# A change to a kernel

A Trainium2 kernel in raw Bass. Each change is traced through the code before it is run; then its result is given, and at the end why.

## The inputs

From the reference program:

~~~python
kernel_name = 'mk_adaln_d1_jaxref_r8_3658cc'
_drawn_inputs = setup_inputs
def setup_inputs(seed: int=0):
    np.random.seed(seed)
    _w = jnp.asarray
    def _L0_attn_setup():
        import jax, jax.numpy as jnp
        import numpy as np
        N_HEAD = 16
        EPS = 1e-06
        def _linear_attention(q, k, v):
            B, H, D = (q.shape[1], q.shape[2], q.shape[3])
            def step(carry, qkv_t):
                S, z = carry
                qt, kt, vt = qkv_t
                S = S + kt[..., :, None] * vt[..., None, :]
                z = z + kt
                num = jnp.einsum('bhi,bhij->bhj', qt, S)
                den = jnp.sum(qt * z, axis=-1, keepdims=True)
                return ((S, z), num / (den + EPS))
            S0 = jnp.zeros((B, H, D, D), q.dtype)
            z0 = jnp.zeros((B, H, D), q.dtype)
            _, y = jax.lax.scan(step, (S0, z0), (q, k, v))
            return y
        key = jax.random.key(seed)
        k1, k2, k3 = jax.random.split(key, 3)
        B, T, C = (2, 256, 128)
        x = jax.random.normal(k1, (B, T, C), dtype=jnp.float32)
        w_attn = jax.random.normal(k2, (C, 3 * C), dtype=jnp.float32) * 0.02
        w_proj = jax.random.normal(k3, (C, C), dtype=jnp.float32) * 0.02
        return {'x': x, 'w_attn': w_attn, 'w_proj': w_proj}
    _L0_attn_in = _L0_attn_setup()
    def _L0_ffn_setup():
        import jax, jax.numpy as jnp
        import numpy as np
        D = 128
        H = 512
        E = 8
        B, N = (2, 256)
        key = jax.random.key(seed)
        ks = jax.random.split(key, 5)
        x = jax.random.normal(ks[0], (B, N, D), dtype=jnp.float32)
        W1 = jax.random.normal(ks[1], (E, D, H), dtype=jnp.float32) / np.sqrt(D)
        W2 = jax.random.normal(ks[2], (E, H, D), dtype=jnp.float32) / np.sqrt(H)
        Wg = jax.random.normal(ks[3], (D, E), dtype=jnp.float32) / np.sqrt(D)
        bg = jax.random.normal(ks[4], (E,), dtype=jnp.float32) * 0.01
        return {'x': x, 'W1': W1, 'W2': W2, 'Wg': Wg, 'bg': bg}
    _L0_ffn_in = _L0_ffn_setup()
    _L0_c = _w((lambda *s: np.random.randn(*s).astype(np.float32) * 0.05)(2, 128))
    _L0_wmod = _w((lambda *s: np.random.randn(*s).astype(np.float32) * 0.05)(128, 6 * 128) * 128 ** (-0.5))
    _d = {'L0_attn_x': _L0_attn_in['x'], 'L0_attn_w_attn': _L0_attn_in['w_attn'], 'L0_attn_w_proj': _L0_attn_in['w_proj'], 'L0_ffn_W1': _L0_ffn_in['W1'], 'L0_ffn_W2': _L0_ffn_in['W2'], 'L0_ffn_Wg': _L0_ffn_in['Wg'], 'L0_ffn_bg': _L0_ffn_in['bg'], 'L0_c': _L0_c, 'L0_wmod': _L0_wmod}
    _x0 = _d['L0_attn_x']
    _d['L0_attn_x'] = jax.random.normal(jax.random.fold_in(jax.random.key(seed), 1), (2, 2048, 128), dtype=_x0.dtype)
    del _x0
    return _d
def setup_inputs(seed=0):
    import zlib
    import numpy as np
    out = dict(_drawn_inputs(seed))
    spreads = {}
    factors = {'L0_attn_w_attn': 8.0, 'L0_attn_w_proj': 8.0, 'L0_ffn_bg': 3.051}
    for name, (base, spread) in spreads.items():
        noise = np.random.default_rng([zlib.crc32(name.encode()), seed]).standard_normal(out[name].shape)
        drawn = base * np.exp(spread * noise) if base else spread * noise
        out[name] = jnp.asarray(drawn.astype(out[name].dtype))
    for name, factor in factors.items():
        out[name] = (out[name] * factor).astype(out[name].dtype)
    return out
~~~

## The kernel

This version passes the check below. Parts that the changes do not touch are left out, as marked.

~~~python
from contextlib import ExitStack
import concourse.bass as bass
from concourse import mybir
F32 = mybir.dt.float32
I32 = mybir.dt.int32
ALU = mybir.AluOpType
ACT = mybir.ActivationFunctionType
AX = mybir.AxisListType
B, T, C = 2, 2048, 128
HEADS, HD = 16, 8
E, HID = 8, 512
P = 128
NT = B * T // P
GT = 4
HEAD, TAIL = slice(0, 2 * GT), slice(2 * GT, NT)
FIRST, LAST = 0, 1
G = NT // GT
L = 64
# ... lines 19 to 23 left out
QUADS = 4
# ... lines 25 to 29 left out
EARLY = GT * (G - 2) - (E - 1)
# ... lines 31 to 35 left out
def wait_ge(eng, sem, value):
    if not isinstance(value, int) or value > 0:
        eng.wait_ge(sem, value)
class Count:
    def __init__(self, eng, sem, before=0):
        self.eng, self.sem, self.before, self.n = eng, sem, before, 0
# ... lines 42 to 47 left out
def build(nc, x, w_attn, w_proj, w1, w2, wg, bg, c, wmod, out):
    sorted_rows = nc.dram_tensor("sorted_rows", ((E * EXPERT_TILES + 1) * P, ROW), F32, kind="Internal").ap()
    with ExitStack() as ctx:
        def sb(name, shape, dt=F32):
            return ctx.enter_context(nc.sbuf_tensor(name, shape, dt))
# ... lines 53 to 69 left out
        sa_col = sb("sa_col", [P, B])
        ca1_col = sb("ca1_col", [P, B])
        mod_bc = sb("mod_bc", [P, B, 4, C])
        gate_a = sb("gate_a", [P, B, 2, C])
        gate_s = sb("gate_s", [P, B, 2, C])
        ident = sb("ident", [P, P])
        ones = sb("ones", [P, P])
        zeros = sb("zeros", [P, ROW])
        upper = sb("upper", [P, P])
        block = sb("block", [P, P])
        block_b = sb("block_b", [P, B, 4 * HD])
        quad_head = sb("quad_head", [P, QUADS])
        causal = sb("causal", [P, 2, 2, L])
        iota_tok = sb("iota_tok", [1, E, NT])
        iota_tile = sb("iota_tile", [1, ROUNDS * RING, E])
        prefer = sb("prefer", [P, GT, E])
        stats = sb("stats", [P, NT, 6])
        mean = sb("mean", [P, NT])
        var = sb("var", [P, NT])
        diff = sb("diff", [P, NT])
        root = sb("root", [P, NT])
        rstd, shift = sb("rstd", [P, NT]), sb("shift", [P, NT])
        minus_half = sb("minus_half", [P, GT])
        stats2 = sb("stats2", [P, GT, 6])
# ... lines 94 to 102 left out
        k_t = [sb(f"k_t{n}", [P, GT * P]) for n in range(2)]
        k_q = [sb(f"k_q{n}", [P, QUADS, GT * P]) for n in range(2)]
        q_m = [sb(f"q_m{n}", [P, QUADS, GT * P]) for n in range(2)]
# ... lines 106 to 113 left out
        probs = sb("probs", [P, 2, B, QUADS, QUADS * L])
# ... lines 115 to 158 left out
        w1_cur = [k_q[0][:, n, :] for n in range(WBUFS)]
        w2_cur = [k_q[1][:, n, :].rearrange("p (k c) -> p k c", k=HC) for n in range(WBUFS)]
# ... lines 161 to 166 left out
        x_in = [sem(f"x_in{g}") for g in range(G)]
        c_in, wmod_in, wqkv_in, wproj_in, wgate_in, w1_in, w2_in = (
            sem(n) for n in ("c_in", "wmod_in", "wqkv_in", "wproj_in", "wgate_in", "w1_in", "w2_in"))
        consts, masks = sem("consts"), sem("masks")
        c_exp_done, c_ready, cols_mm, mod_mm, quad_ready, mod_out, gate_chain, gates_ready = (
            sem(n) for n in ("c_exp_done", "c_ready", "cols_mm", "mod_mm", "quad_ready", "mod_out", "gate_chain",
# ... lines 173 to 177 left out
        eq_ready, ek_ready, q_ready, k_ready, qm_ready = (
            sem(n) for n in ("eq_ready", "ek_ready", "q_ready", "k_ready", "qm_ready"))
        v_ready, kn_ready, kq_ready, qz_ready, inv_ready, inv_mm, rden_ready = (
            sem(n) for n in ("v_ready", "kn_ready", "kq_ready", "qz_ready", "inv_ready", "inv_mm", "rden_ready"))
# ... lines 182 to 184 left out
        var2_ready, guess2_ready, norm2_ready, centred, plain_ready = (
            sem(n) for n in ("var2_ready", "guess2_ready", "norm2_ready", "centred", "plain_ready"))
# ... lines 187 to 208 left out
        def _(sp):
# ... lines 210 to 212 left out
            for g in range(G):
# ... lines 214 to 217 left out
            def tile_of(n):
                return sp.value_load(t_row_i[0:1, n:n + 1] if isinstance(n, int) else t_row_i[0:1, bass.ds(n, 1)],
                                     min_val=0, max_val=E * EXPERT_TILES)
            def fetch(tile, row, there):
                sp.dma_start(row, sorted_v[bass.ds(tile, 1)].rearrange("o p c -> p (o c)")).then_inc(there, 16)
            def load(n, ring):
                tile = tile_of(n)
                if not isinstance(n, int) or n >= RING * OPEN:
# ... lines 226 to 228 left out
            sp.wait_ge(y_mm, 1 + 4 * (G - 1))
            sp.wait_ge(score_mm, 8 * (G - 1))
            for half in range(2):
                sp.wait_ge(scattered[half], 16 * (GT * (G // 2 - 1) + half))
            for n in range(RING):
                load(n, n)
            sp.wait_ge(y_mm, 1 + 4 * G)
# ... lines 236 to 245 left out
            with sp.Fori(OPEN, ROUNDS - 1) as k:
# ... lines 247 to 253 left out
        def _(pool):
# ... lines 255 to 263 left out
            bl = block[:].rearrange("p (h j) -> p h j", j=HD)
# ... lines 265 to 267 left out
            nc.gpsimd.affine_select(out=bl, in_=bl, compare_op=ALU.is_ge, fill=0.0, base=HD - 1,
                                    pattern=[[HD, HEADS], [0, HD]], channel_multiplier=-1).then_inc(masks, 1)
            chain.link(nc.gpsimd.memset(causal[:], 1.0))
            for half in range(2):
                for part in range(2):
                    at = L * half + 32 * part
                    rows = slice(at, at + 32)
                    last = nc.gpsimd.affine_select(out=causal[rows], in_=causal[rows], compare_op=ALU.is_ge, fill=0.0,
                                                   base=-32 * part, pattern=[[64 * part - 32, 2], [0, 2], [1, L]],
                                                   channel_multiplier=-1)
                    if part == 0:
                        chain.link(last)
                last.then_inc(masks, 1)
                pool.wait_ge(masks, 2 + half)
            for n in range(2):
                nc.gpsimd.memset(v_m[n][:], 0.0).then_inc(masks, 1)
            for n in range(2):
                nc.gpsimd.memset(k_q[n][:], 0.0).then_inc(masks, 1)
            for n in range(2):
                nc.gpsimd.memset(k_n[n][:], 0.0).then_inc(masks, 1)
# ... lines 288 to 293 left out
            nc.gpsimd.iota(iota_tok[:], pattern=[[0, E], [P, NT]], base=0, channel_multiplier=0,
                           allow_small_or_imprecise_dtypes=True).then_inc(masks, 1)
            nc.gpsimd.iota(iota_tile[:], pattern=[[1, ROUNDS * RING], [0, E]], base=0, channel_multiplier=0,
                           allow_small_or_imprecise_dtypes=True).then_inc(masks, 1)
            nc.gpsimd.iota(prefer[:], pattern=[[0, GT], [-1, E]], base=E, channel_multiplier=0,
                           allow_small_or_imprecise_dtypes=True).then_inc(masks, 1)
            nc.gpsimd.iota(counts[:], pattern=[[REGION, E], [0, GT + 1]], base=0, channel_multiplier=0,
                           allow_small_or_imprecise_dtypes=True).then_inc(masks, 1)
            nc.gpsimd.iota(region[:], pattern=[[REGION, E]], base=0, channel_multiplier=0,
                           allow_small_or_imprecise_dtypes=True).then_inc(masks, 1)
# ... lines 304 to 308 left out
            nc.gpsimd.memset(carry[:, :, 0:1], 0.0).then_inc(masks, 1)
            gates = Count(pool, gate_chain)
            pool.wait_ge(var_ready, 2)
            nc.gpsimd.tensor_tensor(root[:, TAIL], var[:, TAIL], minus_half[:, 0:1].broadcast_to([P, NT - 2 * GT]), ALU.pow
                                    ).then_inc(root_ready, 1)
            pool.wait_ge(probs_ready, 2)
            for b in range(B):
                g_in = mod_bc[:, b, 0:4:3, :]
                gates.link(nc.gpsimd.tensor_scalar(gate_s[:, b], g_in, 0.0, None, ALU.is_ge))
                gates.link(nc.gpsimd.tensor_scalar(gate_s[:, b], gate_s[:, b], 2.0, -1.0, ALU.mult, ALU.add))
                gates.link(nc.gpsimd.tensor_tensor(gate_a[:, b], gate_s[:, b], g_in, ALU.mult))
                gates.link(nc.gpsimd.tensor_scalar(gate_a[:, b], gate_a[:, b], MOD_MIN, None, ALU.max))
                gates.link(nc.gpsimd.tensor_tensor(g_in, gate_a[:, b], gate_s[:, b], ALU.mult))
            pool.wait_ge(wproj_in, 16)
            for b in range(B):
                last = nc.gpsimd.tensor_tensor(wproj_b[:, b], wproj[:], mod_bc[:, b, 0], ALU.mult)
# ... lines 325 to 327 left out
            for n in range(2):
                nc.gpsimd.tensor_copy(row_buf[n][:, :, 2 * C:3 * C].rearrange("p (b s) c -> p b s c", b=B),
                                      mod_bc[:, :, 3, :].unsqueeze(2).broadcast_to([P, B, 2, C])
# ... lines 331 to 334 left out
            def route_norm(r, par):
                ready = r + 1 if isinstance(r, int) else pool.to_reg(r + 1)
                x1, h2 = row_buf[par][:, :, C:2 * C], row_buf[par][:, :, 0:C]
                pool.wait_ge(masks, 2)
                pool.wait_ge(norm2_ready, ready)
                nc.gpsimd.tensor_tensor(h2, x1, mean2[:].unsqueeze(2).broadcast_to([P, GT, C]), ALU.subtract
                                        ).then_inc(centred, 1)
                pool.wait_ge(masks, 2)
                pool.wait_ge(centred, ready)
                nc.gpsimd.tensor_tensor(h2, h2, rstd2[:].unsqueeze(2).broadcast_to([P, GT, C]), ALU.mult
                                        ).then_inc(plain_ready, 1)
            def route_scatter(r, par):
                there = r + 1 if isinstance(r, int) else pool.to_reg(r + 1)
                pool.wait_ge(gate_rows, 2)
                pool.wait_ge(slots_ready, there)
                for t in range(GT):
# ... lines 351 to 363 stand in the diff
            route_scatter(G - 2, 0)
            def rows_out(n, ring):
                ready = n + 1 if isinstance(n, int) else pool.to_reg(n + 1)
                pool.wait_ge(gate_rows, 2)
                pool.wait_ge(yrow_ready, ready)
                pool.indirect_dma_start(out_rows, bass.IndirectOffsetOnAxis(ap=slot_token[ring][:], axis=0),
                                        y_row[ring], None, bounds_check=B * T - 1, oob_is_err=False
                                        ).then_inc(row_out[ring], 16)
            for n in range(RING * OPEN):
                if n == SCATTER_AT:
                    route_scatter(G - 1, 1)
                rows_out(n, n % RING)
            with pool.Fori(OPEN, ROUNDS - 1) as k:
# ... lines 377 to 381 left out
        def _(act):
# ... lines 383 to 389 left out
            def front_norm(f):
                if not isinstance(f, int) or f:
                    if isinstance(f, int) and f == 2:
# ... lines 393 to 399 left out
            def front_ht(f):
                act.wait_ge(xt_mm, f + 1)
                for b in range(B):
                    cols = slice(2 * P * b, 2 * P * b + 2 * P)
# ... lines 404 to 406 left out
            def front_exp(f, chain):
# ... lines 408 to 413 left out
                act.wait_ge(k_ready, f)
                nc.scalar.activation(exp_k[:], relu_k[:], ACT.Exp, scale=-1.0).then_inc(ek_ready, 1)
            def masked_q(f, par):
                act.wait_ge(q_ready, f + 1)
                for a in range(QUADS):
                    last = nc.scalar.activation(q_m[par][:, a, :], q_t[par][:], ACT.Copy, scale=quad_head[:, a:a + 1])
                last.then_inc(qm_ready, 1)
            def front_v(f, par):
                act.wait_ge(v_mm, f + 1)
                nc.scalar.activation(v_n[par][:], F0[:].rearrange("p (n c) -> p n c", n=CHUNKS), ACT.Copy)
                for half in range(2):
                    rows = slice(L * half, L * half + L)
                    for a in range(2):
                        at = HD * (2 * half + a)
                        last = nc.scalar.activation(
                            v_m[par][rows, :, a, :].rearrange("p n (q r) -> p n q r", q=QUADS)[:, :, :, at:at + HD],
# ... lines 430 to 435 stand in the diff
                    last = nc.scalar.activation(k_q[par][rows, q, :], k_t[par][rows, :], ACT.Copy)
                last.then_inc(kq_ready, 1)
            def front_kn(f, par):
                act.wait_ge(kt_mm, f + 1)
                for half in range(2):
                    rows = slice(L * half, L * half + L)
                    last = nc.scalar.activation(
                        k_n[par][rows].rearrange("p n (q h r) -> p n q h r", q=QUADS, h=2)[:, :, :, half, :],
                        F1[rows].rearrange("p (n q r) -> p n q r", n=CHUNKS, q=QUADS), ACT.Copy)
                last.then_inc(kn_ready, 1)
            def front_rden(f, par):
                act.wait_ge(inv_mm, f + 1)
                nc.scalar.activation(rden[par][:], F2[:], ACT.Copy).then_inc(rden_ready, 1)
            def route_turned(r):
                act.wait_ge(h2t_mm, r + 1)
                nc.scalar.activation(h2_t[:], F0[:], ACT.Copy).then_inc(h2t_ready, 1)
            def step(g, par, chain, front=True, norm=True, route=True):
                f, fpar = g + 1, 1 - par
                if front:
# ... lines 455 to 467 stand in the diff
            act.wait_ge(norm_ready, 1)
            front_norm(0)
            front_ht(0)
            act.wait_ge(quad_ready, 1)
            front_exp(0, chain)
# ... lines 473 to 478 stand in the diff
            step(0, 0, chain, route=False)
            before = chain.n
            with act.Fori(0, G // 2 - 2) as k:
                step(2 * k + 1, 1, Count(act, act_chain, before + 4 * k))
                step(2 * k + 2, 0, Count(act, act_chain, before + 4 * k + 2))
            chain.n = before + 2 * (G - 4)
            step(G - 3, 1, chain)
            step(G - 2, 0, chain, norm=False)
            step(G - 1, 1, None, front=False, norm=False)
# ... lines 488 to 501 left out
            def load_code(codes, k):
                return act.value_load(codes[0:1, k:k + 1] if isinstance(k, int) else codes[0:1, bass.ds(k, 1)],
                                      min_val=0, max_val=E ** RING - 1)
            act.wait_ge(w1_in, 16)
            act.wait_ge(score_mm, 8 * (G - 1))
# ... lines 507 to 512 left out
            for n in range(RING * OPEN):
                hidden(n, n % 2)
                if n == TURN_AT + 1:
                    route_turned(G - 1)
# ... lines 517 to 538 left out
            with act.Fori(OPEN, ROUNDS - 1) as k:
# ... lines 540 to 542 left out
        def _(dve):
            V = nc.vector
            chain = Count(dve, dve_chain)
            def spread(st, mean, diff, var, chain):
# ... lines 547 to 549 left out
                V.tensor_scalar(mean, mean, 0.5, None, ALU.mult)
                V.tensor_scalar(var, var, 1.0 / C, EPS, ALU.mult, ALU.add)
                chain.link(V.tensor_tensor(diff, diff, diff, ALU.mult))
                return V.scalar_tensor_tensor(out=var, in0=diff, scalar=0.25, in1=var, op0=ALU.mult, op1=ALU.add)
            def newton(rstd, guess, tmp, var, chain):
                chain.link(V.tensor_tensor(tmp, guess, guess, ALU.mult))
                chain.link(V.tensor_tensor(tmp, tmp, var, ALU.mult))
                chain.link(V.tensor_scalar(tmp, tmp, -0.5, 1.5, ALU.mult, ALU.add))
                return V.tensor_tensor(rstd, guess, tmp, ALU.mult)
# ... lines 559 to 566 left out
            def first_rstd(tiles):
                chain.link(newton(rstd[:, tiles], root[:, tiles], diff[:, tiles], var[:, tiles], chain))
                V.scalar_tensor_tensor(out=shift[:, tiles], in0=mean[:, tiles], scalar=-1.0, in1=rstd[:, tiles],
                                       op0=ALU.mult, op1=ALU.mult).then_inc(norm_ready, 1)
# ... lines 571 to 573 left out
            chain.link(V.tensor_tensor(c_silu[:], c_col[:], c_exp[:], ALU.mult))
            dve.wait_ge(consts, 2)
            for b in range(B):
                last = V.tensor_scalar(c_bc[:, b, :], ones[:], c_silu[:, b:b + 1], None, ALU.mult)
# ... lines 578 to 581 left out
            V.tensor_scalar(ca1_col[:], F1[:, B:2 * B], 1.0, None, ALU.add)
            V.tensor_copy(bg_bc[:], F2[:, 0:E])
            dve.wait_ge(root_ready, 1)
            chain.link(V.reciprocal(root[:, HEAD], root[:, HEAD]))
            first_rstd(HEAD)
            dve.wait_ge(masks, 1)
            chain.link(V.tensor_reduce(quad_head[:], block[:].rearrange("p (q a j) -> p a q j", q=QUADS, a=QUADS
                                                                       )[:, :, :, 0], AX.X, ALU.add))
            for b in range(B):
                last = V.tensor_copy(block_b[:, b].rearrange("p (a j) -> p a j", j=HD),
                                     quad_head[:].unsqueeze(2).broadcast_to([P, QUADS, HD]))
            last.then_inc(quad_ready, 1)
            V.memset(den[:, 0:1], 0.0).then_inc(y_ready, 2)
            V.memset(den[:, 1:2], 0.0).then_inc(x1_ready, 1)
            first_spread(range(2, G), TAIL)
            dve.wait_ge(mod_mm, 1)
            for b in range(B):
                last = V.tensor_copy(mod_bc[:, b].rearrange("p k c -> p (k c)"), [S0, S1][b][:])
                last.then_inc(probs_ready, 1)
            dve.wait_ge(masks, 3)
            def front_elu_q(f, par):
                dve.wait_ge(eq_ready, f + 1)
                V.scalar_tensor_tensor(out=q_t[par][:], in0=F1[:], scalar=0.0, in1=exp_q[:], op0=ALU.max,
                                       op1=ALU.add).then_inc(q_ready, 1)
            def front_elu_k(f, par):
                dve.wait_ge(ek_ready, f + 1)
                V.scalar_tensor_tensor(out=k_t[par][:], in0=F2[:], scalar=0.0, in1=exp_k[:], op0=ALU.max,
                                       op1=ALU.add).then_inc(k_ready, 1)
            def first_z_and_rden(chain):
                dve.wait_ge(k_ready, 1)
                for b in range(B):
                    cols = slice(2 * P * b, 2 * P * b + 2 * P)
                    last = V.tensor_tensor_scan(z_t[0][:, cols], ones[:, 0:1].broadcast_to([P, 2 * P]),
                                                k_t[0][:, cols], 0.0, ALU.mult, ALU.add)
                chain.link(last)
                V.tensor_tensor(qz[:], z_t[0][:], q_t[0][:], ALU.mult).then_inc(qz_ready, 1)
                rden_and_slots(0, 0, 0, chain, True, False)
            def core_probs(g, s, b, part):
                wait_ge(dve, y_mm, 4 * g + 2 * s - 1)
                dve.wait_ge(score_mm, 8 * g + 4 * s + 2 * b + part + 1)
                V.tensor_tensor(probs[:, s, b, 2 * part:2 * part + 2, :],
                                score_bank[part][:].rearrange("p (q t) -> p q t", q=2),
                                causal[:].rearrange("p n a t -> p (n a t)").unsqueeze(1).broadcast_to(
                                    [P, 2, QUADS * L]), ALU.mult).then_inc(probs_ready, 1)
            def core_state(g, u):
                dve.wait_ge(kv_mm, 4 * g + u + 1)
                V.tensor_tensor(state[:, u % 2].rearrange("p b (h r) -> p b h r", h=2),
                                ST[:, 0:B * 2 * HD].rearrange("p (b r) -> p b r", r=2 * HD).unsqueeze(2).broadcast_to(
                                    [P, B, 2, 2 * HD]),
                                block_b[:].rearrange("p b (h r) -> p b h r", h=2), ALU.mult
                                ).then_inc(state_ready, 1)
            def core_y(g, par, u):
# ... lines 634 to 638 left out
                V.tensor_tensor(y_n[:, s, :, L * half:L * half + L],
                                y_bank[half][:, 0:2 * L].rearrange("p (b t) -> p b t", b=B), r,
                                ALU.mult).then_inc(y_ready, 1)
            def core_x1(g, par, turn):
                if par:
                    dve.wait_ge(scattered[1], 16 * GT * turn + 16)
                elif not isinstance(g, int) or g:
                    dve.wait_ge(scattered[0], 16 * GT * turn)
                if not isinstance(g, int) or g:
# ... lines 648 to 651 left out
            def route_stats(r, par, chain):
# ... lines 653 to 655 left out
                if not isinstance(r, int) or r:
                    dve.wait_ge(plain_ready, r)
# ... lines 658 to 662 left out
            def route_modulate(r, par, chain, norm=False):
                if norm:
                    for t in range(GT):
                        last = V.tensor_scalar(row_buf[par][:, t, 0:C], row_buf[par][:, t, C:2 * C],
                                               mean2[:, t:t + 1], rstd2[:, t:t + 1], ALU.subtract, ALU.mult)
                    chain.link(last)
                else:
                    dve.wait_ge(plain_ready, r + 1)
                h2 = row_buf[par][:, :, 0:C].rearrange("p (b s) c -> p b s c", b=B)
                chain.link(V.tensor_tensor(h2, h2, mod_bc[:, :, 2, :].unsqueeze(2).broadcast_to([P, B, 2, C]),
                                           ALU.mult))
                V.tensor_tensor(h2, h2, mod_bc[:, :, 1, :].unsqueeze(2).broadcast_to([P, B, 2, C]),
                                ALU.add).then_inc(h2_ready, 1)
            def z_and_argmax(f, par, r, chain, front, route):
                def scan(b):
                    return V.tensor_tensor_scan(z_t[par][:, 2 * P * b:2 * P * b + 2 * P],
                                                ones[:, 0:1].broadcast_to([P, 2 * P]),
                                                k_t[par][:, 2 * P * b:2 * P * b + 2 * P],
                                                z_t[1 - par][:, 2 * P * b + 2 * P - 1:2 * P * b + 2 * P],
                                                ALU.mult, ALU.add)
                if route:
                    dve.wait_ge(logit_mm, r + 1)
                    a = V.tensor_tensor(logit[:], LOGIT.rearrange("p (n e) -> p n e", e=E),
                                        bg_bc[:].unsqueeze(1).broadcast_to([P, GT, E]), ALU.add)
                if front:
                    dve.wait_ge(k_ready, f + 1)
                chain.link(a if route else None, scan(0) if front else None)
                if route:
                    a = V.tensor_reduce(best[:], logit[:], AX.X, ALU.max)
                chain.link(a if route else None, scan(1) if front else None)
                if route:
                    a = V.tensor_tensor(logit[:], logit[:], best[:].unsqueeze(2).broadcast_to([P, GT, E]), ALU.is_ge)
                if front:
                    V.tensor_tensor(qz[:], z_t[par][:], q_t[par][:], ALU.mult).then_inc(qz_ready, 1)
                if route:
                    chain.link(a)
                    chain.link(V.tensor_tensor(logit[:], logit[:], prefer[:], ALU.mult))
                    chain.link(V.tensor_reduce(best[:], logit[:], AX.X, ALU.max))
                    V.tensor_tensor(onehot[:], logit[:], best[:].unsqueeze(2).broadcast_to([P, GT, E]),
                                    ALU.is_equal).then_inc(onehot_ready, 1)
            def rden_and_slots(f, r, par, chain, front, route):
                if front:
                    dve.wait_ge(den_mm, f + 1)
                    b = V.tensor_scalar(den[:], F2[:, 0:GT * HEADS], DEN_EPS, None, ALU.add)
                if route:
                    dve.wait_ge(rank_mm, r + 1)
                    a = V.tensor_copy(counts[:, :, 1:GT + 1], TOTAL.rearrange("p (n e) -> p e n", e=E))
                chain.link(a if route else None, b if front else None)
                if front:
                    b = V.reciprocal(den_inv[:], den[:])
                if route:
                    a = V.tensor_tensor_scan(place[:].rearrange("p e n -> p (e n)"),
                                             carry[:].rearrange("p e n -> p (e n)"),
                                             counts[:].rearrange("p e n -> p (e n)"), 0.0, ALU.mult, ALU.add)
                chain.link(a if route else None, b if front else None)
                if route and isinstance(r, int) and r == G - 1:
                    V.tensor_copy(tail_i[:], place[0:1, :, GT]).then_inc(tails_ready, 1)
                if route:
                    a = V.tensor_tensor(pick_row[:], RANK.rearrange("p (n e) -> p n e", e=E),
                                        place[:, :, 0:GT].rearrange("p e n -> p n e"), ALU.add)
                if front:
                    V.tensor_copy(qz[:].rearrange("p (n j) -> p n j", j=HD),
                                  den_inv[:].unsqueeze(2).broadcast_to([P, GT * HEADS, HD])).then_inc(inv_ready, 1)
                if route:
                    chain.link(a)
                    a = V.tensor_tensor(pick_row[:], pick_row[:], onehot[:], ALU.mult)
                    V.tensor_copy(counts[:, :, 0:1], place[:, :, GT:GT + 1])
                    chain.link(a)
                    chain.link(V.tensor_reduce(slot_f[:], pick_row[:], AX.X, ALU.add))
                    V.tensor_copy(slot_i[par][:], slot_f[:]).then_inc(slots_ready, 1)
            LINKS = 3 + 3 + 1 + 7 + 7
            def step(g, par, turn, chain, front=True, route=True):
                f, fpar = g + 1, 1 - par
                n = chain.n
                core_probs(g, 0, 1, LAST)
                if route:
                    route_stats(g - 1, 1 - par, chain)
                core_y(g, par, 0)
                if not front:
                    early_full(chain)
                    core_state(g, 2)
                    core_probs(g, 1, 0, FIRST)
                if route:
                    route_newton(g - 1, chain)
                if front:
                    front_elu_q(f, fpar)
                    front_elu_k(f, fpar)
                    core_state(g, 2)
                    core_probs(g, 1, 0, FIRST)
                core_probs(g, 1, 0, LAST)
                core_y(g, par, 1)
                if route:
                    route_modulate(g - 1, 1 - par, chain)
                core_probs(g, 1, 1, FIRST)
                if not front:
                    early_table(chain)
                core_probs(g, 1, 1, LAST)
                core_state(g, 3)
                z_and_argmax(f, fpar, g - 1, chain, front, route)
                core_y(g, par, 2)
                if front:
                    core_state(g, 4)
                    core_probs(f, 0, 0, FIRST)
                rden_and_slots(f, g - 1, 1 - par, chain, front, route)
                if front:
                    core_probs(f, 0, 0, LAST)
                core_y(g, par, 3)
                if front:
                    core_state(f, 1)
                    core_probs(f, 0, 1, FIRST)
                else:
                    first_w2()
                core_x1(g, par, turn)
                if front and route:
                    assert chain.n - n == LINKS, chain.n - n
# ... lines 778 to 787 left out
            step(0, 0, 0, chain, route=False)
            dve.wait_ge(masks, 15)
            dve.wait_ge(gates_ready, 1)
            before = chain.n
            with dve.Fori(0, G // 2 - 1) as k:
                step(2 * k + 1, 1, k, Count(dve, dve_chain, before + 2 * LINKS * k))
                step(2 * k + 2, 0, k + 1, Count(dve, dve_chain, before + 2 * LINKS * k + LINKS))
            chain.n = before + LINKS * (G - 2)
            def early_full(chain):
                chain.link(V.scalar_tensor_tensor(out=cnt[:], in0=place[0:1, :, GT], scalar=-float(P), in1=region[:],
                                                  op0=ALU.add, op1=ALU.subtract))
                chain.link(V.tensor_tensor(r_cmp[:], cnt[:].unsqueeze(2).broadcast_to([1, E, NT]), iota_tok[:],
                                           ALU.is_ge))
                chain.link(V.tensor_reduce(full_e[:], r_cmp[:], AX.X, ALU.add))
                V.tensor_scalar(tiles_e[:], full_e[:], -1.0, float(EXPERT_TILES), ALU.mult, ALU.add)
                chain.link(V.tensor_tensor_scan(full_cum[:], ones[0:1, 0:1].broadcast_to([1, E]), full_e[:], 0.0,
                                                ALU.mult, ALU.add))
            def early_table(chain):
                n = OPEN * RING
                chain.link(V.tensor_tensor(t_cmp[:, 0:n], full_cum[:].unsqueeze(1).broadcast_to([1, n, E]),
                                           iota_tile[:, 0:n], ALU.is_le))
                a = V.tensor_tensor(t_skip[:, 0:n], t_cmp[:, 0:n], tiles_e[:].unsqueeze(1).broadcast_to([1, n, E]),
                                    ALU.mult)
                chain.link(a, V.tensor_reduce(t_exp[:, 0:n], t_cmp[:, 0:n], AX.X, ALU.add))
                a = V.tensor_reduce(t_row[:, 0:n], t_skip[:, 0:n], AX.X, ALU.add)
                chain.link(a, V.tensor_tensor(
                    digits[:, 0:n].rearrange("o (k r) -> o k r", r=RING),
                    t_exp[:, 0:n].rearrange("o (k r) -> o k r", r=RING),
                    eights[:].unsqueeze(1).broadcast_to([1, OPEN, RING]), ALU.mult))
                V.tensor_tensor(t_row_i[:, 0:EARLY], t_row[:, 0:EARLY], iota_tile[:, 0:EARLY, 0], ALU.add
                                ).then_inc(early_rows, 1)
                chain.link(V.tensor_reduce(code[:, 0:OPEN], digits[:, 0:n].rearrange("o (k r) -> o k r", r=RING), AX.X,
# ... lines 820 to 827 left out
            def late_rest(chain):
                chain.link(V.tensor_tensor(cnt[:], place[0:1, :, GT], region[:], ALU.subtract))
                chain.link(V.tensor_tensor(r_cmp[:], cnt[:].unsqueeze(2).broadcast_to([1, E, NT]), iota_tok[:],
                                           ALU.is_gt))
                chain.link(V.tensor_reduce(tiles_e[:], r_cmp[:], AX.X, ALU.add))
# ... lines 833 to 835 left out
                chain.link(V.tensor_tensor_scan(tiles_cum[:], ones[0:1, 0:1].broadcast_to([1, E]), tiles_e[:],
                                                float(EARLY), ALU.mult, ALU.add))
            def late_table(chain):
                k = OPEN - 1
                n, rounds = slice(RING * k, RING * ROUNDS), ROUNDS - k
                tiles = RING * rounds
                chain.link(V.tensor_tensor(t_cmp[:, n], tiles_cum[:].unsqueeze(1).broadcast_to([1, tiles, E]),
                                           iota_tile[:, n], ALU.is_le))
                a = V.tensor_tensor(t_skip[:, n], t_cmp[:, n], done_step[:].unsqueeze(1).broadcast_to([1, tiles, E]),
                                    ALU.mult)
                chain.link(a, V.tensor_reduce(t_exp[:, n], t_cmp[:, n], AX.X, ALU.add))
                a = V.tensor_reduce(t_row[:, n], t_skip[:, n], AX.X, ALU.add)
# ... lines 848 to 850 left out
                chain.link(a, V.tensor_tensor(
                    digits[:, n].rearrange("o (k r) -> o k r", r=RING),
                    t_exp[:, n].rearrange("o (k r) -> o k r", r=RING),
                    eights[:].unsqueeze(1).broadcast_to([1, rounds, RING]), ALU.mult))
                late = slice(EARLY, RING * ROUNDS)
                V.tensor_scalar(t_row_i[:, late], t_row[:, late], float(E * EXPERT_TILES), None, ALU.min
                                ).then_inc(rows_ready, 1)
                chain.link(V.tensor_reduce(code[:, k:ROUNDS], digits[:, n].rearrange("o (k r) -> o k r", r=RING), AX.X,
                                           ALU.add))
                V.tensor_copy(t_code[:, k:ROUNDS], code[:, k:ROUNDS]).then_inc(codes_ready, 1)
            def load_code(codes, k):
                return dve.value_load(codes[0:1, k:k + 1] if isinstance(k, int) else codes[0:1, bass.ds(k, 1)],
# ... lines 863 to 867 left out
            def finish(n, par, ring, bank, k):
                if isinstance(n, int) and RING <= n < RING * OPEN:
                    row = own_row[n - RING]
                    dve.wait_ge(own_in[n - RING], 16)
                else:
                    row = slot_row[ring]
                    dve.wait_ge(row_in[ring], 16 if isinstance(n, int) and n < RING else 16 * k + 16 - 16 * (OPEN - 1))
# ... lines 875 to 877 left out
                V.tensor_tensor(y_gated[par], down_bank[bank][:, 0:C], row[:, 2 * C:3 * C], ALU.mult
# ... lines 879 to 892 left out
            step(G - 1, 1, G // 2 - 1, chain, front=False)
            route_stats(G - 1, 1, chain)
# ... lines 895 to 897 left out
            route_newton(G - 1, chain)
            early_slot(0)
            dve.wait_ge(norm2_ready, G)
            route_modulate(G - 1, 1, chain, norm=True)
            for n in range(1, LOGITS_AT):
                early_slot(n)
            z_and_argmax(G, 0, G - 1, chain, False, True)
            for n in range(LOGITS_AT, RANK_AT):
                early_slot(n)
            rden_and_slots(G, G - 1, 1, chain, False, True)
# ... lines 908 to 927 left out
            with dve.Fori(OPEN + 1, ROUNDS - 1) as k:
# ... lines 929 to 931 left out
        def _(pe):
# ... lines 933 to 948 left out
            def front_x(f):
                pe.wait_ge(xhat_ready, f + 1)
                pe.wait_ge(v_ready, f)
                if not isinstance(f, int) or f >= 1:
# ... lines 953 to 956 left out
            def token_rows(n, half):
                if n % 2 == 0:
                    return [(slice(L * half, L * half + L), slice(n * L, n * L + L))]
                return [(slice(L * half + 32 - 32 * part, L * half + 64 - 32 * part),
                         slice(n * L + 32 * part, n * L + 32 * part + 32)) for part in range(2)]
            def front_qkv(f):
# ... lines 963 to 967 left out
                wv = wqkv[:, 2 * C:3 * C].rearrange("p (q h r) -> p q h r", q=QUADS, h=2)
                for n in range(CHUNKS):
                    for half in range(2):
                        for rows, at in token_rows(n, half):
                            last = mm(F0[rows, n * L:(n + 1) * L], h_t[:, at], wv[:, :, half, :], start=True, stop=True)
                last.then_inc(v_mm, 1)
            def front_kt(f, par):
                pe.wait_ge(k_ready, f + 1)
                eye = ident[:].rearrange("p (q h r) -> p q h r", q=QUADS, h=2)
                for n in range(CHUNKS):
                    for half in range(2):
                        for rows, at in token_rows(n, half):
                            last = mm(F1[rows, n * L:(n + 1) * L], k_t[par][:, at], eye[:, :, half, :],
                                      start=True, stop=True)
                last.then_inc(kt_mm, 1)
            def front_den(f):
                pe.wait_ge(qz_ready, f + 1)
                for t in range(GT):
                    for j in range(4):
                        rows = slice(32 * j, 32 * j + 32)
                        last = mm(F2[rows, HEADS * t:HEADS * t + HEADS], qz[:, t * P + 32 * j:t * P + 32 * j + 32],
                                  block[:].rearrange("p (h j) -> p h j", j=HD)[:, :, 0], start=True, stop=True)
                last.then_inc(den_mm, 1)
            def front_inv(f):
                pe.wait_ge(inv_ready, f + 1)
                for t in range(GT):
                    last = nc.tensor.transpose(F2[:, t * P:(t + 1) * P], qz[:, t * P:(t + 1) * P], ident[:])
                last.then_inc(inv_mm, 1)
            def core_scores(g, par, s, b, part):
                t = 2 * b + s
                if s == 0 and b == 0 and part == 0:
                    pe.wait_ge(qm_ready, g + 1)
                    pe.wait_ge(kq_ready, g + 1)
                pe.wait_ge(probs_ready, 8 * g + 4 * s + 2 * b + part + 1)
                for q in range(2 * part, 2 * part + 2):
                    for n in range(2):
                        tok = t * P + n * L
                        out_of = score_bank[part][:, 256 * (q % 2) + 128 * n:256 * (q % 2) + 128 * n + 128].rearrange(
                            "p (a t) -> p a t", a=2)
                        for keys in (1 - n, n):
                            for half in range(2):
                                at = L * half + 32 * (keys ^ n)
                                last = mm(out_of[at:at + 32, :, 32 * keys:L],
                                          k_q[par][:, q, tok + 32 * keys:tok + 32 * keys + 32],
# ... lines 1012 to 1014 left out
            def core_across(g, par, u):
# ... lines 1016 to 1021 left out
                for b in range(B):
                    n = 2 * (2 * b + s) + half
                    for q in range(QUADS):
                        last = mm(ST[32 * q:32 * q + 32, 2 * HD * b:2 * HD * (b + 1)],
                                  k_n[par][:, n, 32 * q:32 * q + 32], v_n[par][:, n, 2 * HD * q:2 * HD * (q + 1)],
                                  start=False, stop=True, skip_group_check=True)
                last.then_inc(kv_mm, 1)
                for b in range(B):
                    tok = (2 * b + s) * P + half * L
                    for q in range(QUADS):
                        rows = slice(32 * q, 32 * q + 32)
                        mm(y_bank[half][rows, b * L:b * L + L], state[rows, half, b, :], q_t[par][rows, tok:tok + L],
                           start=(b == 0), stop=False, skip_group_check=True)
# ... lines 1035 to 1041 stand in the diff
                    for a in range(2):
                        for q in range(QUADS):
                            last = mm(y_bank[half][32 * q:32 * q + 32, b * L:b * L + L],
                                      v_m[par][:, 2 * (2 * b + s) + half, a, 32 * q:32 * q + 32],
                                      probs[:, s, b, q, (2 * half + a) * L:(2 * half + a + 1) * L], start=False,
                                      stop=(a == 1), skip_group_check=True)
                last.then_inc(y_mm, 1)
            def core_proj(g, front, route):
                if route:
                    pe.wait_ge(slots_ready, g)
                elif front:
# ... lines 1053 to 1058 left out
            def route_turn(r, par, front=False):
                pe.wait_ge(h2_ready, r + 1)
                if front:
# ... lines 1062 to 1065 left out
            def route_logits(r):
                pe.wait_ge(h2t_ready, r + 1)
                for t in range(GT):
                    for j in range(4):
                        rows = slice(32 * j, 32 * j + 32)
                        last = mm(LOGIT[rows, t * E:(t + 1) * E], h2_t[:, t * P + 32 * j:t * P + 32 * j + 32], wg_sb[:],
                                  start=True, stop=True)
                last.then_inc(logit_mm, 1)
            def route_rank(r):
                pe.wait_ge(onehot_ready, r + 1)
                hot = onehot[:].rearrange("p n e -> p (n e)")
                for out_of, table in ((RANK, upper), (TOTAL, ones)):
                    for j in range(4):
                        rows = slice(32 * j, 32 * j + 32)
                        last = mm(out_of[rows], table[:, rows], hot, start=True, stop=True)
                last.then_inc(rank_mm, 1)
            def step(g, par, front=True, route=True):
                f, fpar = g + 1, 1 - par
                core_scores(g, par, 0, 1, LAST)
                if front:
                    front_x(f)
                core_within(g, par, 0)
                if front:
                    front_qkv(f)
                core_across(g, par, 1)
                core_scores(g, par, 1, 0, FIRST)
                core_scores(g, par, 1, 0, LAST)
                core_within(g, par, 1)
                if front:
                    front_kt(f, fpar)
                core_across(g, par, 2)
                core_scores(g, par, 1, 1, FIRST)
                if route:
                    route_turn(g - 1, 1 - par, front)
                core_scores(g, par, 1, 1, LAST)
                if route:
                    route_logits(g - 1)
                core_within(g, par, 2)
                core_across(g, par, 3)
                if front:
                    core_scores(f, fpar, 0, 0, FIRST)
                    front_den(f)
                if route:
                    route_rank(g - 1)
                core_within(g, par, 3)
                if front:
                    core_scores(f, fpar, 0, 0, LAST)
                    core_across(f, fpar, 0)
                    core_scores(f, fpar, 0, 1, FIRST)
                    front_inv(f)
                core_proj(g, front, route)
            front_x(0)
            pe.wait_ge(wqkv_in, 16)
            front_qkv(0)
            front_kt(0, 0)
            front_den(0)
            front_inv(0)
            core_scores(0, 0, 0, 0, FIRST)
            core_scores(0, 0, 0, 0, LAST)
            core_across(0, 0, 0)
# ... lines 1126 to 1134 stand in the diff
                    row = own_row[n - RING]
                    pe.wait_ge(own_in[n - RING], 16)
                else:
                    row = slot_row[ring]
                    pe.wait_ge(row_in[ring], 16 if isinstance(n, int) and n < RING else 16 * k + 16 - 16 * (OPEN - 1))
                wait_ge(pe, col_ready, n - 1)
                nc.tensor.transpose(turn_bank[ring % 2][:, 0:P], row[:, 0:C], ident[:]).then_inc(row_mm, 1)
            def expert_up(n, par, wbuf):
# ... lines 1143 to 1157 left out
            pe.wait_ge(rden_ready, G)
# ... lines 1159 to 1161 left out
            for n in range(RING * OPEN):
                if n == LOGITS_AT:
                    route_logits(G - 1)
                if n == RANK_AT:
                    route_rank(G - 1)
                expert_turn(n + 2, (n + 2) % RING, (n + 2) // RING)
                expert_up(n + 1, (n + 1) % 2, (n + 1) % WBUFS)
                if n == TURN_AT:
                    route_turn(G - 1, 1)
# ... lines 1171 to 1180 left out
            with pe.Fori(OPEN, ROUNDS - 1) as k:
# ... lines 1182 to 1204 left out
~~~

## The check

Each version is built for the chip and then run in the instruction-level simulator with its race detector on. The run must end, and the outputs must be finite and agree with the reference within bounds. A version can fail by a data race, a semaphore race, a deadlock, NaN or inf, wrong values, a read of memory that it has not written, or a refusal by the build. The simulator fills memory that was never written with NaN and refuses most reads of bytes that still belong to an earlier tile.

## Change 1, to the kernel above

~~~diff
--- before.py
+++ after.py
@@ -351,13 +351,23 @@
                     pool.indirect_dma_start(sorted_rows,
                                             bass.IndirectOffsetOnAxis(ap=slot_i[par][:, t:t + 1], axis=0),
                                             row_buf[par][:, t, :], None).then_inc(scattered[par], 16)
+            def front_kq(f, par):
+                there = f + 1 if isinstance(f, int) else pool.to_reg(f + 1)
+                pool.wait_ge(masks, 7)
+                pool.wait_ge(plain_ready, there - 2 if isinstance(f, int) else pool.to_reg(f - 1))
+                pool.wait_ge(k_ready, there)
+                for q in range(QUADS):
+                    rows = slice(32 * q, 32 * q + 32)
+                    last = nc.gpsimd.tensor_copy(k_q[par][rows, q, :], k_t[par][rows, :])
+                last.then_inc(kq_ready, 1)
+                pool.wait_ge(kq_ready, there)
             def route(r, par):
                 route_root(r)
                 route_norm(r, par)
+                front_kq(r + 2, par)
                 route_scatter(r, par)
-            with pool.Fori(0, G // 2 - 1) as k:
-                route(2 * k, 0)
-                route(2 * k + 1, 1)
+            for r in range(G - 2):
+                route(r, r % 2)
             route_root(G - 2)
             route_norm(G - 2, 0)
             route_root(G - 1)
@@ -430,6 +440,7 @@
                             F0[rows].rearrange("p (n q a j) -> p n q a j", n=CHUNKS, q=QUADS, a=2)[:, :, :, a, :],
                             ACT.Copy)
                 last.then_inc(v_ready, 1)
+            def first_kq(f, par):
                 act.wait_ge(k_ready, f + 1)
                 for q in range(QUADS):
                     rows = slice(32 * q, 32 * q + 32)
@@ -455,13 +466,16 @@
                     front_ht(f)
                     front_exp(f, chain)
                     front_v(f, fpar)
+                    if not route:
+                        first_kq(f, fpar)
+                if route:
+                    route_turned(g - 1)
+                if front:
+                    masked_q(f, fpar)
                     front_kn(f, fpar)
                 if norm:
                     front_norm(f + 1)
-                if route:
-                    route_turned(g - 1)
-                if front:
-                    masked_q(f, fpar)
+                if front:
                     front_rden(f, fpar)
             act.wait_ge(var_ready, 1)
             nc.scalar.activation(root[:, HEAD], var[:, HEAD], ACT.Sqrt).then_inc(root_ready, 1)
@@ -473,6 +487,7 @@
             act.wait_ge(masks, 9)
             masked_q(0, 0)
             front_v(0, 0)
+            first_kq(0, 0)
             front_norm(1)
             front_kn(0, 0)
             front_rden(0, 0)
@@ -1035,7 +1050,6 @@
             def core_within(g, par, u):
                 s, half = u // 2, u % 2
                 masked = 2 + 8 * g + 4 * s + 4
-                masked = masked if isinstance(masked, int) else pe.to_reg(masked)
                 pe.wait_ge(masks, 5)
                 pe.wait_ge(probs_ready, masked)
                 for b in range(B):
@@ -1126,9 +1140,8 @@
             core_scores(0, 0, 0, 1, FIRST)
             pe.wait_ge(gates_ready, 1)
             step(0, 0, route=False)
-            with pe.Fori(0, G // 2 - 1) as k:
-                step(2 * k + 1, 1)
-                step(2 * k + 2, 0)
+            for g in range(1, G - 1):
+                step(g, g % 2)
             step(G - 1, 1, front=False)
             def expert_turn(n, ring, k):
                 if isinstance(n, int) and RING <= n < RING * OPEN:
~~~

### Trace

1. Hunks in order.
- Pool: new `front_kq` copies `k_t[par]` into `k_q[par]` on GpSimd, waits on `masks`, `plain_ready`, `k_ready`, `kq_ready`, increments `kq_ready`. It is called as `front_kq(r + 2, par)` inside `route`. The pool `Fori` becomes `for r in range(G - 2)`.
- ACT: the tail of `front_v` (the `k_ready` wait and the `k_q` copies) is split off as `first_kq`.
- ACT `step`: `first_kq` runs only when `not route`. `route_turned` and `masked_q` move ahead of `front_kn` and `front_norm`.
- ACT prologue: `first_kq(0, 0)` is added after `front_v(0, 0)`.
- PE `core_within`: the `to_reg` line is dropped.
- PE: the `Fori` becomes `for g in range(1, G - 1)`.

2. Numbers. NT = 32 and G = 8. Pool runs r = 0..5, so f = 2..7, with `par = r % 2 = f % 2`. ACT writes f = 0 in the prologue and f = 1 in `step(0, 0, route=False)` with fpar = 1. That gives 8 increments of `kq_ready`, matching `pe.wait_ge(kq_ready, g + 1)` for g = 0..7. The PE loop covers g = 1..6 with parity g % 2, the same sequence as the old loop. With g an int, `masked` is an int, so the dropped `to_reg` line did nothing.

3. Operand legality. Both operands of the GpSimd `tensor_copy` are fp32 SBUF tensors, and none is in PSUM. The partition slices start at 0, 32, 64 and 96, the same on input and output. `k_t[par]` is written by `front_elu_k(f, fpar)`, and `pool.wait_ge(k_ready, there)` with there = f + 1 orders the read after that write.

4. Does pool's first `kq_ready` increment follow ACT's second?
- Pool f = 2 waits for `k_ready >= 3`.
- DVE's `front_elu_k(2)` waits for `ek_ready >= 3`, which comes from ACT's `front_exp(2)` in step 1, queued behind `first_kq(1)` in step 0.
- The Trainium skill, "PSUM — Partial Sum Buffer", calls the ScalarE queue strict FIFO, which alone gives issue order.
- A semaphore path runs through PE: `k_ready >= 3` needs DVE step 1, which comes after `core_probs(1, 0, 0, FIRST)` in DVE step 0. That waited for `score_mm >= 9`, and PE produced that after `kq_ready >= 2`.
- So value 3 can only be pool's, and `pool.wait_ge(kq_ready, there)` keeps later values in sequence.

5. Write-after-read on `k_q[par]`. Pool's f overwrites what `core_scores(f - 2, ...)` read.
- `front_elu_k(f)` sits in DVE step g = f − 1.
- It follows `core_probs(f - 2, 1, 1, LAST)` in step f − 2, which waits for `score_mm >= 8(f-2) + 8`, the last score of group f − 2.
- For f = 2 this is 8, and for f = 7 it is 48.
- The `k_ready` wait carries this order to pool.
- The zeroing memsets of `k_q` are covered through ACT's `wait_ge(masks, 9)` before `first_kq(0, 0)`, upstream of the same chain.

6. Write-after-read on `k_t[par]`. DVE's `front_elu_k(f + 2)` in step f + 1 must follow pool's read for f. In DVE step f − 1, `core_probs(f, 0, 0, FIRST)` waits on a score that PE issued after `kq_ready >= f + 1`. That increment sits on the last of four copies; each Q7 core serves only its own partitions, and the copies cover disjoint ones. The read is therefore finished two DVE steps early.

7. Pool's `plain_ready` wait. For an int f the value is `there - 2 = f - 1 = r + 1`, which the preceding `route_norm(r)` increments. It is met at once. The unrolled loop avoids computing `r + 2` in registers.

8. Does the new pool position form a cycle? Take r = 0, f = 2.
- Pool's `route_norm(0)` needs `norm2_ready >= 1` from `route_newton(0)` in DVE step 1.
- `front_kq(2)` needs `front_elu_k(2)`, slightly later in DVE step 1.
- PE needs `kq_ready >= 3` late in step 1, at `core_scores(2, 0, 0, 0, FIRST)`.
- `route_scatter(0)` needs `slots_ready >= 1`, which comes after `core_probs(2, 0, 0, FIRST)`, and it sits after `front_kq` on pool.
- All waits point forward, and r = 3 and r = 5 repeat the same pattern.

9. ACT reorder against PE step g. PE order is `front_qkv(f)`, `front_kt(f)`, `route_turn(g - 1)`, `route_logits`, `core_scores(f, 0, 0, FIRST)`, `front_inv`. New ACT order is `front_v`, `route_turned`, `masked_q`, `front_kn`, `front_norm(f + 1)`, `front_rden`.
- `route_turned(g - 1)` waits on `h2t_mm` from `route_turn`. It now runs before `front_kn(f)`.
- So any PE or DVE wait on `kn_ready >= f + 1` or `xhat_ready >= f + 2` ahead of `route_turn` would be a cycle.
- `route_turn(r, par, front)` has an `if front:` wait, but its target is in the left-out lines 1062 to 1065.
- `route_turned` reads F0, so the transpose writes F0, whose previous reader is `front_v`. `front_kn` reads F1. The buffer at stake for `route_turn` is therefore F0, released by `v_ready`, which ACT still gives first.
- `xhat_ready >= f + 2` is awaited only at `front_x` of the next step.

10. PSUM collisions from the reorder.
- `front_kn(f)` now reads F1 later, after `masked_q`.
- The printed writers of F1 are `front_kt(f)` and, by `front_elu_q` reading F1, the q part of `front_qkv(f + 1)`.
- `front_x(f + 1)` waits for `xhat_ready >= f + 2` from `front_norm(f + 1)`, which still follows `front_kn(f)` on ACT. For f = 7 no further front write exists.
- PE's `route_logits`, `front_den` and `route_rank` can now run before `front_kn` finishes, because `h2t_ready` no longer implies it. `front_den` writes F2.
- The banks of `LOGIT`, `RANK` and `TOTAL` are defined in left-out lines. No printed line places them in F1.
- The Trainium skill, "PSUM — Partial Sum Buffer", makes access by two engines to one bank × quadrant at the same time a collision, so this placement is the open point.

11. Waits lost from `front_v`. The `k_ready` wait leaves ACT for f ≥ 2. `front_kn` waits on `kt_mm`, which PE gives after `pe.wait_ge(k_ready, f + 1)`. `masked_q` has its own `q_ready` wait, and `front_exp` keeps `act.wait_ge(k_ready, f)`. Writing `k_n[par]` later only lengthens its distance from earlier readers. Its consumer `core_across(f, fpar, 0)` has its waits in left-out lines and comes after `route_logits`, so no cycle arises there.

12. Aliases `w1_cur` and `w2_cur` on `k_q`. The printed `score_mm >= 8 * (G - 1)` wait includes `core_scores(7, 0, 0, FIRST)`, issued after `kq_ready >= 8`. Pool's last write therefore precedes reuse of those buffers.

13. Weighing. The semaphore counts match, both directions of `k_q` and `k_t` are ordered, and the printed waits form no cycle. The riskiest new access is pool's overwrite of `k_q[par]`, closed by `pool.wait_ge(k_ready, there)` through DVE's `score_mm` wait. What remains is a possible race on F1 from the delayed `front_kn`, then a cycle at `route_turn`'s unprinted wait. On the printed lines the forecast is a pass.

Verdict before the run: it passes the check (chance of passing: 66 in 100).

### Result

The version failed with a data race.

~~~text
RaceCondition: Serialization hazard (Pool instruction with Q7 core 2 reading SBUF partitions 32-47 then Pool instruction with Q7 core 0 reading SBUF partitions 32-47): the earlier instruction completes at semaphore $171 >= 64 and engine Pool has only waited for $171 >= 0 when the current instruction issues; two Q7 cores both reading, or both writing, the same 16 SBUF partitions at the same time can corrupt data and hang the Pool engine (seen on trn2 hardware). Make the Pool engine wait for the earlier instruction's completion before it issues the current one.
Earlier instruction:
I-764 :  PL DMACopy out=[dt.float32@sorted_rows_set:[[392, 33920], [1, 392]]] in=[dt.float32@row_buf0_set+1176:[[1568, 128], [1, 392]], dt.int32@slot_i0_set+3:[[4, 128], [1, 1]], R[Pool_last_index_762]] queue=qPoolDynamic mode=Copy oob_is_err=True cce_op=AluOpType.bypass single_packet=False ant_dge_precooked=False  update:S[scattered0]+=16
Current instruction:
I-777 :  PL TensorCopy out=[dt.float32@k_q1_set+66048:[[2048, 32], [1, 512]]] in=[dt.float32@k_t1_set+16384:[[512, 32], [1, 512]]] 
~~~

## Trying a fix

`$171` is `scattered0`. I-764 is the fourth scatter of `route_scatter(0, 0)`: it reads `row_buf0` and `slot_i0`, core 2 taking partitions 32-47, and completes at 64. I-777 is the q = 1 copy of `front_kq(3, 1)` from `k_t1`. Its slice starts at partition 32, so core 0 serves 32-47. Pool waited for `kq_ready` before the scatter, but `route(1, 1)` waits nowhere for `scattered[0]`, hence 0. The added call `front_kq(r + 2, par)` brings the fault, and every later r repeats it with alternating buffers. Before the copies, Pool must see the preceding group's full scatter count. `scattered[1]` carries 16 extra, as the waits in `core_x1` and on SP show: 64, 80, 128, 144, 192 for f = 3 to 7. A wait in `front_kq` leaves earlier Pool work free to overlap the DMAs.

~~~diff
--- before.py
+++ after.py
@@ -357,4 +357,6 @@
                 pool.wait_ge(plain_ready, there - 2 if isinstance(f, int) else pool.to_reg(f - 1))
                 pool.wait_ge(k_ready, there)
+                if f > 2:
+                    pool.wait_ge(scattered[1 - par], 16 * (GT * ((f - 1) // 2) + 1 - par))
                 for q in range(QUADS):
                     rows = slice(32 * q, 32 * q + 32)
~~~

Each wait covers all four scatters of group f - 3, already issued by Pool, so it adds no cycle; the next increments of that semaphore come later on Pool. The scatter that follows the copies is kept apart by `kq_ready`. Group f = 2 has no earlier scatter and passed this point. The extra 16 is the count most easily missed. What remains is a second fault hidden so far, above all F1 or a left-out wait behind the ACT reorder. Chance of passing: 80 in 100.

The patched version passed the check.

The pass confirms that waiting for the earlier scatter's full count removes the hazard, with the extra 16 counted; the patched version was not run on a chip. The patch cures the fault and gives up overlap between those DMAs and the copies. "Pool must see" is too strong: operands starting at partition 0 would keep each core on its own partitions. What adds the extra 16 is not printed.

## Why change 1 failed

The rule comes from the message: two Q7 cores both reading, or both writing, the same 16 partitions at once can corrupt data and hang Pool. Cores count from the operand's start partition. Before the change ACT made these copies, and the printed compute behind a scatter (`route_norm`) starts at partition 0. The hazard is real on trn2 (chip not run); the Trainium skill, "GPSIMD Engine Reference", states that consecutive Pool instructions are no barrier between cores.

The trace in hindsight. Step 6 assumed "each Q7 core serves only its own partitions". Cores count from the start partition, so all four copies run on cores 0 and 1. No step paired them with the previous trip's scatter; step 8 examined `route_scatter(0)` only for cycles.

Step 7's "It is met at once" is false: the wait holds until `route_norm` completes. With `pool.wait_ge(kq_ready, there)` it fences the offset copies from `route_norm` before them and from `route_scatter` after them, but not from the previous trip's scatter. Listing unfinished Pool instructions would have shown no printed Pool wait on `scattered`.

Step 12 miscounts: `score_mm >= 56` ends at `core_scores(6, 0, 1, 1, LAST)`, and group 7's first score is the 57th. The wait covers `k_q[0]` only.

The patched version keeps the ACT order behind the F1 race and the `route_turn` cycle suspected in step 13; the simulator reported neither, and a chip was not run.

To carry over. When a change adds a GpSimd compute instruction whose operand starts at a partition other than 0, list every earlier Pool instruction that may be unfinished when it issues, indirect DMAs from the previous loop trip included, and every later one that may issue before it completes. Wherever the two instructions would have different Q7 cores both reading, or both writing, the same 16 partitions, check that a wait or an explicit drain on Pool holds the later one until the earlier one has completed.
